# A change to a kernel

A Trainium2 kernel in Tile for eight cores. Each change is traced through the code before it is run; then its result is given, and at the end why.

## The inputs

From the reference program:

~~~python
kernel_name = 'mk_adj_ffn_d1_adj_r2_a2bb0b'
_drawn_inputs = setup_float32
def setup_float32(seed: int=0):
    np.random.seed(seed)
    _w = jnp.asarray
    def _rec_inputs():
        import jax
        import jax.numpy as jnp
        _gk = jax.random.key(0)
        x = -0.0002928 + 1 * jax.random.normal(jax.random.fold_in(_gk, 1), (2048, 256), jnp.float32)
        _w = (1.0 + jnp.arange(2048, dtype=jnp.float32)) ** (-0.5)
        _w = _w / _w.mean()
        _pij = jnp.clip(0.00195312 * _w[:, None] * _w[None, :], 0.0, 1.0)
        _a = jax.random.uniform(jax.random.fold_in(_gk, 2), (2048, 2048)) < _pij
        _a = jnp.logical_or(_a, jnp.eye(2048, dtype=bool))
        _af = _a.astype(jnp.float32)
        _af = _af * jax.random.uniform(jax.random.fold_in(_gk, 3), (2048, 2048), jnp.float32, 0.05, 1)
        adj = _af
        return (x, adj)
    x, adj = _rec_inputs()
    def _L0_gnn_setup():
        import jax, jax.numpy as jnp
        import numpy as np
        N = 4096
        DIN = 256
        DOUT = 256
        key = jax.random.key(0)
        k1, k2, k3 = jax.random.split(key, 3)
        x = jax.random.normal(k1, (N, DIN), dtype=jnp.float32)
        adj = jax.random.uniform(k2, (N, N), dtype=jnp.float32)
        W = jax.random.normal(k3, (DIN, DOUT), dtype=jnp.float32) * (1.0 / np.sqrt(DIN))
        b = jnp.zeros((DOUT,), dtype=jnp.float32)
        return {'x': x, 'adj': adj, 'W': W, 'b': b}
    _L0_gnn_all = _L0_gnn_setup()
    _L0_gnn_in = {k: v for k, v in _L0_gnn_all.items() if k in ('W', 'b')}
    del _L0_gnn_all
    def _L0_ffn_setup():
        import jax, jax.numpy as jnp
        import numpy as np
        TOP_K = 2
        key = jax.random.key(0)
        ks = jax.random.split(key, 4)
        B, S, D, H, E = (2, 2048, 256, 1024, 8)
        scale_in = 1.0 / np.sqrt(D)
        scale_h = 1.0 / np.sqrt(H)
        return {'x': jax.random.normal(ks[0], (B, S, D), dtype=jnp.float32), 'gate_w': jax.random.normal(ks[1], (D, E), dtype=jnp.float32) * scale_in, 'gate_b': jnp.zeros((E,), dtype=jnp.float32), 'w1': jax.random.normal(ks[2], (E, D, H), dtype=jnp.float32) * scale_in, 'b1': jnp.zeros((E, H), dtype=jnp.float32), 'w2': jax.random.normal(ks[3], (E, H, D), dtype=jnp.float32) * scale_h, 'b2': jnp.zeros((E, D), dtype=jnp.float32)}
    _L0_ffn_all = _L0_ffn_setup()
    _L0_ffn_in = {k: v for k, v in _L0_ffn_all.items() if k in ('gate_w', 'gate_b', 'w1', 'b1', 'w2', 'b2')}
    del _L0_ffn_all
    return {'x': x, 'adj': adj, 'L0_gnn_W': _L0_gnn_in['W'], 'L0_gnn_b': _L0_gnn_in['b'], 'L0_ffn_gate_w': _L0_ffn_in['gate_w'], 'L0_ffn_gate_b': _L0_ffn_in['gate_b'], 'L0_ffn_w1': _L0_ffn_in['w1'], 'L0_ffn_b1': _L0_ffn_in['b1'], 'L0_ffn_w2': _L0_ffn_in['w2'], 'L0_ffn_b2': _L0_ffn_in['b2']}
def setup_float32(seed=0):
    import zlib
    import numpy as np
    out = dict(_drawn_inputs(seed))
    spreads = {'L0_gnn_b': (0.0, 0.1),
     'L0_ffn_gate_b': (0.0, 0.1),
     'L0_ffn_b1': (0.0, 0.296),
     'L0_ffn_b2': (0.0, 0.1)}
    factors = {}
    for name, (base, spread) in spreads.items():
        noise = np.random.default_rng([zlib.crc32(name.encode()), seed]).standard_normal(out[name].shape)
        drawn = base * np.exp(spread * noise) if base else spread * noise
        out[name] = jnp.asarray(drawn.astype(out[name].dtype))
    for name, factor in factors.items():
        out[name] = (out[name] * factor).astype(out[name].dtype)
    return out
def setup_inputs():
    return {k: jnp.asarray(v).astype(jnp.bfloat16) for k, v in setup_float32(0).items()}
~~~

## The kernel

This version passes the check below.

~~~python
import contextlib
import types
import concourse.bass as bass
import concourse.tile as tile
from concourse import mybir
from concourse.libnrt import PhysicalAddress, get_dma_mask_from_physical, logical_to_physical_core_id
F32 = mybir.dt.float32
BF = mybir.dt.bfloat16
ALU = mybir.AluOpType
ACTF = mybir.ActivationFunctionType
ENG = mybir.EngineType
P = 128
EPS = 1e-5
C = 104
BIG = 512.0
def input_shard_spec():
    return {"adj": (("core_a", "core_b", "hbm"), None)}
def kernel(tc, ins, outs):
    nc = tc.nc
    x, adj = ins["x"], ins["adj"]
    W, bg = ins["L0_gnn_W"], ins["L0_gnn_b"]
    gw, gb = ins["L0_ffn_gate_w"], ins["L0_ffn_gate_b"]
    w1, b1, w2, b2 = ins["L0_ffn_w1"], ins["L0_ffn_b1"], ins["L0_ffn_w2"], ins["L0_ffn_b2"]
    out = outs[0]
    groups = [list(range(8))]
    pid = nc.scalar.partition_id()
    def after(dma, inst):
        tc.add_manual_dep(dma.ins, inst.ins.name,
                          mybir.DependencyInfo(mybir.DependencyClass.Sync, mybir.DependencyReason.DATA),
                          reason="bulk load behind the exchange")
    def later(inst, first):
        tc.add_manual_dep(inst.ins, first.ins.name,
                          mybir.DependencyInfo(mybir.DependencyClass.NoSync, mybir.DependencyReason.DATA),
                          reason="issue order")
    with tc.sbuf_pool(name="const", bufs=1) as cp, tc.sbuf_pool(name="work", bufs=1) as wp, \
         tc.sbuf_pool(name="rot", bufs=2) as rp, tc.psum_pool(name="ps", bufs=1) as pp:
        def big(shape, dt, name):
            return pp.tile(shape, dt, name=name, tag="w", bufs=3)
        def small(shape, dt, name):
            return pp.tile(shape, dt, name=name, tag="s", bufs=1)
        with tc.manual_schedule(engines={ENG.PE, ENG.DVE, ENG.Activation}):
            cuts = [0, 768, 1280, 1792, 2048]
            adj_sb = [cp.tile([P, 2, cuts[k + 1] - cuts[k]], BF, name=f"adj_sb{k}") for k in range(4)]
            adj_v = adj[:, :].rearrange("(p c) j -> p c j", c=2)
            x_own = cp.tile([P, 2, 256], BF, name="x_own")
            xcuts = [0, 4, 6, 8]
            x_sb = [cp.tile([P, xcuts[k + 1] - xcuts[k], 2, 256], BF, name=f"x_sb{k}") for k in range(3)]
            W_sb = cp.tile([P, 2, 256], BF, name="W_sb")
            for k in range(4):
                nc.sync.dma_start(out=adj_sb[k][:], in_=adj_v[:, :, cuts[k]:cuts[k + 1]])
            nc.scalar.dma_start(out=x_own[:], in_=x[bass.ds(pid * 256, 256), :].rearrange("(p c) d -> p c d", c=2))
            x_v = x[:, :].rearrange("(r p c) d -> p r c d", r=8, c=2)
            w1_sb = cp.tile([P, 8, 2, 1024], BF, name="w1_sb")
            w2_sb = cp.tile([P, 8, 8, 256], BF, name="w2_sb")
            for k in range(3):
                if k == 2:
                    nc.sync.dma_start(out=W_sb[:], in_=W[:, :].rearrange("(c p) n -> p c n", p=P))
                x_load = nc.sync.dma_start(out=x_sb[k][:], in_=x_v[:, xcuts[k]:xcuts[k + 1]])
            idb = cp.tile([P, P], BF, name="idb")
            idf = cp.tile([P, P], F32, name="idf")
            tri = cp.tile([P, P], BF, name="tri")
            iota = cp.tile([P, C], F32, name="iota")
            ones_b = cp.tile([P, 256], BF, name="ones_b")
            eps_t = cp.tile([P, 1], F32, name="eps_t")
            junk = wp.tile([P, 4], F32, name="junk")
            own = cp.tile([P, 2, 256], BF, name="own")
            near = cp.tile([P, 2, 256], BF, name="near")
            far = [cp.tile([P, 6, 256], BF, name=f"far{c}") for c in range(2)]
            nc.vector.memset(ones_b[:], 1.0)
            nc.vector.memset(eps_t[:], EPS)
            bg_sb = cp.tile([P, 256], BF, name="bg_sb")
            b1_sb = cp.tile([P, P], BF, name="b1_sb")
            b2_sb = cp.tile([P, 256], BF, name="b2_sb")
            gate = cp.tile([P, 2, P], BF, name="gate")
            rankp = cp.tile([P, 2, P], BF, name="rankp")
            slot_id = cp.tile([P, 1], F32, name="slot_id")
            nc.vector.memset(bg_sb[:], 0.0)
            nc.vector.memset(b1_sb[:], 0.0)
            nc.vector.memset(b2_sb[:], 0.0)
            nc.vector.memset(gate[:], 0.0)
            nc.vector.memset(near[:], 0.0)
            for c in range(2):
                nc.vector.memset(far[c][:], 0.0)
            nc.scalar.activation(out=junk[:, 0:1], in_=eps_t[:], func=ACTF.Sqrt)
            nc.gpsimd.memset(idb[:], 0.0)
            nc.gpsimd.affine_select(out=idb[:], in_=idb[:], compare_op=ALU.not_equal, fill=1.0, base=0,
                                    pattern=[[-1, P]], channel_multiplier=1)
            nc.gpsimd.memset(idf[:], 0.0)
            nc.gpsimd.affine_select(out=idf[:], in_=idf[:], compare_op=ALU.not_equal, fill=1.0, base=0,
                                    pattern=[[-1, P]], channel_multiplier=1)
            nc.gpsimd.dma_start(out=bg_sb[0:1], in_=bg[:].unsqueeze(0))
            gw_sb = cp.tile([P, 2, 8], BF, name="gw_sb")
            nc.gpsimd.dma_start(out=gw_sb[:], in_=gw[:, :].rearrange("(c p) n -> p c n", p=P))
            gb_sb = cp.tile([P, 8], BF, name="gb_sb")
            nc.gpsimd.dma_start(out=gb_sb[:], in_=gb[:].partition_broadcast(P))
            nc.gpsimd.dma_start(out=b1_sb[0:64], in_=b1[:, :].rearrange("e (c p) -> (e c) p", p=P))
            nc.gpsimd.dma_start(out=b2_sb[0:8], in_=b2[:, :])
            mv = wp.tile([P, 2, 2], F32, name="mv")
            st = wp.tile([P, 2, 6], F32, name="st")
            rn = wp.tile([P, 3, 2], F32, name="rn")
            part = wp.tile([P, 2, 4], F32, name="part")
            sd = wp.tile([P, 2], F32, name="sd")
            junk3 = [[wp.tile([P, cuts[q + 1] - cuts[q]], BF, name=f"junk3_{c}{q}") for q in range(4)] for c in range(2)]
            rs = wp.tile([P, 2], F32, name="rs")
            junk2 = wp.tile([P, 768], BF, name="junk2")
            adjT = cp.tile([P, 16, 256], BF, name="adjT")
            warm = pp.tile([P, 512], F32, name="warm", tag="a0")
            nc.vector.memset(rn[:, 2], 1.0)
            def heat(n, into=None):
                for _ in range(n):
                    nc.tensor.matmul((into or warm)[:, 0:256], lhsT=ones_b[:, 0:P], rhs=ones_b[:], start=True, stop=True)
            tps = {}
            def flip(k0, n):
                for k in range(k0, k0 + n):
                    if k % 4 == 0:
                        tps[k // 4] = big([P, 4, 256], BF, "tp") if k < 12 else pp.tile([P, 4, 256], BF, name="tp", tag="y", bufs=2)
                    r, cj = k // 2, k % 2
                    q = max(i for i in range(4) if cuts[i] <= r * 256)
                    lo = r * 256 - cuts[q]
                    for ci in range(2):
                        nc.tensor.transpose(tps[k // 4][:, k % 4, ci * P:(ci + 1) * P], adj_sb[q][:, ci, lo + cj:lo + 256:2], idb[:])
            def rowsum(out, q, c):
                n = cuts[q + 1] - cuts[q]
                nc.vector.tensor_scalar(out=junk3[c][q][:], in0=adj_sb[q][:, c], scalar1=1.0, scalar2=0.0, op0=ALU.mult, op1=ALU.add,
                                        accum_out=out)
            def rowpart(q):
                n = cuts[q + 1] - cuts[q]
                rowsum(part[:, 0, q:q + 1], q, 0)
                nc.scalar.activation(out=junk2[:, 0:n], in_=adj_sb[q][:, 1], func=ACTF.Copy, accum_out=part[:, 1, q:q + 1])
            heat(13)
            flip(0, 6)
            rowpart(0)
            flip(6, 4)
            rowpart(1)
            for c in range(2):
                nc.vector.bn_stats(out=st[:, c], in_=x_own[:, c])
            for c in range(2):
                nc.vector.bn_aggr(out=mv[:, c], in_=st[:, c])
            flip(10, 4)
            rowpart(2)
            nc.scalar.activation(out=sd[:], in_=mv[:, :, 1], func=ACTF.Sqrt, bias=eps_t[:])
            flip(14, 2)
            for c in range(2):
                rowsum(part[:, c, 3:4], 3, c)
            nc.vector.tensor_reduce(out=rs[:], in_=part[:], axis=mybir.AxisListType.X, op=ALU.add)
            nc.vector.reciprocal(rn[:, 0], sd[:])
            posm = wp.tile([P, 2], F32, name="posm")
            pre = wp.tile([P, 2], F32, name="pre")
            sq = wp.tile([P, 2], F32, name="sq")
            dinv = wp.tile([P, 2], F32, name="dinv")
            rnm = wp.tile([P, 3, 2], F32, name="rnm")
            scal = wp.tile([P, 3, 2], F32, name="scal")
            nc.vector.tensor_scalar(out=pre[:], in0=rs[:], scalar1=1.2e-38, scalar2=None, op0=ALU.max)
            nc.vector.scalar_tensor_tensor(out=rn[:, 1], in0=mv[:, :, 0], scalar=-1.0, in1=rn[:, 0], op0=ALU.mult, op1=ALU.mult)
            nc.scalar.copy(adjT[:, 0:2], tps[0][:, 0:2])
            nc.scalar.activation(out=sq[:], in_=pre[:], func=ACTF.Sqrt)
            nc.scalar.copy(adjT[:, 2:4], tps[0][:, 2:4])
            nc.scalar.copy(adjT[:, 4:6], tps[1][:, 0:2])
            nc.vector.tensor_scalar(out=posm[:], in0=rs[:], scalar1=0.0, scalar2=None, op0=ALU.is_gt)
            near_ready = nc.vector.tensor_tensor(out=rnm[:], in0=rn[:], in1=posm[:].unsqueeze(1).broadcast_to([P, 3, 2]), op=ALU.mult)
            nc.vector.reciprocal(dinv[:], sq[:])
            nc.vector.tensor_tensor(out=scal[:], in0=rnm[:], in1=dinv[:].unsqueeze(1).broadcast_to([P, 3, 2]), op=ALU.mult)
            after(x_load, near_ready)
            for kind, e in [(k, e) for e in range(6) for k in "12"] + [("1", 6), ("1", 7), ("2", 6), ("2", 7)]:
                if kind == "1":
                    w_load = nc.sync.dma_start(out=w1_sb[:, e], in_=w1[e].rearrange("(c p) h -> p c h", p=P))
                else:
                    w_load = nc.sync.dma_start(out=w2_sb[:, e], in_=w2[e].rearrange("(c p) d -> p c d", p=P))
                later(w_load, x_load)
            ab = wp.tile([P, 8, 2, 2], F32, name="ab")
            with tc.collective(replica_groups=groups, shared_outs=[ab[:]], sems=1) as cc:
                cc.remote_dma_broadcast_einops(ab[:].rearrange("p r k c -> p r (k c)"), scal[:, 0:2].rearrange("p k c -> p (k c)"),
                                               remote_sem=cc.sems[0], repeat="R p f -> S p R f")
                cc.wait_inc(cc.sems[0], 16, acquire=[ab[:]])
            nc.gpsimd.memset(tri[:], 1.0)
            nc.gpsimd.affine_select(out=tri[:], in_=tri[:], compare_op=ALU.is_gt, fill=0.0, base=0,
                                    pattern=[[1, P]], channel_multiplier=-1)
            nc.gpsimd.affine_select(out=tri[:], in_=tri[:], compare_op=ALU.not_equal, fill=-BIG, base=0,
                                    pattern=[[-1, P]], channel_multiplier=1)
            nc.gpsimd.memset(rankp[:], 0.0)
            nc.gpsimd.iota(slot_id[:], pattern=[[0, 1]], base=0, channel_multiplier=1,
                           allow_small_or_imprecise_dtypes=True)
            nc.gpsimd.iota(iota[:], pattern=[[1, C]], base=-int(BIG), channel_multiplier=0,
                                 allow_small_or_imprecise_dtypes=True)
            heat(9)
            sT_ps = small([6, P], F32, "sT_ps")
            nc.tensor.transpose(sT_ps[:], scal[:].rearrange("p k c -> p (k c)"), idf[:])
            sup = [[None] * 2, [big([P, P], F32, f"supB{dc}") for dc in range(2)]]
            u_ps = [pp.tile([P, 256], F32, name="u_ps0", tag="y", bufs=2), big([P, 256], F32, "u_ps1")]
            def seed(ci):
                nc.tensor.matmul(u_ps[ci][:], lhsT=idb[:], rhs=x_own[:, ci], start=True, stop=False)
                nc.tensor.matmul(u_ps[ci][:], lhsT=ones_b[:, 0:P], rhs=bg_sb[:], start=False, stop=False)
            seed(0)
            mine = wp.tile([6, P], F32, name="mine")
            nc.scalar.copy(mine[:], sT_ps[:])
            nc.scalar.copy(adjT[:, 6:8], tps[1][:, 2:4])
            dB = cp.tile([P, 2, P], F32, name="dB")
            seed(1)
            dB_ps = small([P, 2, P], F32, "dB_ps")
            for ci in range(2):
                nc.tensor.matmul(dB_ps[:, ci], lhsT=idf[0:6, 4 + ci:5 + ci].broadcast_to([6, P]), rhs=mine[:], start=True, stop=True)
            nc.vector.tensor_copy(adjT[:, 8:12], tps[2][:])
            nc.vector.tensor_copy(adjT[:, 12:14], tps[3][:, 0:2])
            xs = cp.tile([P, 16, 256], BF, name="xs")
            sup[0] = [pp.tile([P, P], F32, name=f"supA{dc}", tag=f"a{dc}") for dc in range(2)]
            second = iter(range(16))
            def prop(ci, k, dcs=(0, 1)):
                for dc in dcs:
                    nc.tensor.matmul(sup[ci][dc][:], lhsT=xs[:, k, dc * P:(dc + 1) * P], rhs=adjT[:, k, ci * P:(ci + 1) * P],
                                     start=(k == 0), stop=(k == 15))
            for k in range(16):
                r, c = k // 2, k % 2
                q = max(i for i in range(3) if xcuts[i] <= r)
                a_, b_ = ab[:, r, 0, c:c + 1], ab[:, r, 1, c:c + 1]
                if k % 3 == 2:
                    nc.scalar.activation(out=xs[:, k], in_=x_sb[q][:, r - xcuts[q], c], func=ACTF.Identity, scale=a_, bias=b_)
                else:
                    nc.vector.tensor_scalar(out=xs[:, k], in0=x_sb[q][:, r - xcuts[q], c], scalar1=a_, scalar2=b_,
                                                     op0=ALU.mult, op1=ALU.add)
                if k == 1:
                    nc.vector.tensor_copy(adjT[:, 14:16], tps[3][:, 2:4])
                if k == 2:
                    nc.scalar.copy(dB[:], dB_ps[:])
                prop(0, k)
                for _ in range({2: 2, 3: 1, 6: 1, 9: 1, 12: 1}.get(k, 0)):
                    prop(1, next(second))
            warm2 = pp.tile([P, 256], F32, name="warm2", tag="y", bufs=2)
            supT = wp.tile([P, 2, 2, P], BF, name="supT")
            x1b = wp.tile([P, 2, 256], BF, name="x1b")
            mv2 = wp.tile([P, 2, 2], F32, name="mv2")
            st2 = wp.tile([P, 2, 6], F32, name="st2")
            x1T = wp.tile([P, 2, 2, P], BF, name="x1T")
            gmean = wp.tile([P, 8], F32, name="gmean")
            gcf = wp.tile([P, 2, 8], F32, name="gcf")
            ghl = wp.tile([P, 2, 2, 8], BF, name="ghl")
            std = wp.tile([P, 2], F32, name="std")
            r2 = wp.tile([P, 2], F32, name="r2")
            nmr = wp.tile([P, 1], F32, name="nmr")
            hr2 = wp.tile([P, 2], F32, name="hr2")
            lg = wp.tile([P, 2, 8], F32, name="lg")
            m8 = wp.tile([P, 2, 8], F32, name="m8")
            selb = wp.tile([P, 2, 8], BF, name="selb")
            hb = wp.tile([P, 2, 256], BF, name="hb")
            nm = wp.tile([P, 2], F32, name="nm")
            th = wp.tile([P, 2, 8], F32, name="th")
            def scaled(ci):
                for dc in range(2):
                    nc.vector.tensor_tensor(out=supT[:, ci, dc], in0=sup[ci][dc][:], in1=dB[:, ci], op=ALU.mult)
            def update(ci, dcs):
                for dc in dcs:
                    nc.tensor.matmul(u_ps[ci][:], lhsT=supT[:, ci, dc], rhs=W_sb[:, dc], start=False, stop=(dc == 1))
            def updated(ci):
                nc.vector.tensor_tensor(out=x1b[:, ci], in0=u_ps[ci][:], in1=x_own[:, ci], op=ALU.max)
            def flipped(ci, ps):
                for dc in range(2):
                    nc.tensor.transpose(ps[:, dc], x1b[:, ci, dc * P:(dc + 1) * P], idb[:])
                nc.scalar.copy(x1T[:, ci], ps[:])
            def stats(ci):
                nc.vector.bn_aggr(out=mv2[:, ci], in_=st2[:, ci])
                nc.scalar.activation(out=std[:, ci:ci + 1], in_=mv2[:, ci, 1:2], func=ACTF.Sqrt, bias=eps_t[:])
            def logits(ci, ps):
                for n, (hl, dc) in enumerate([(0, 0), (0, 1), (1, 0), (1, 1)]):
                    nc.tensor.matmul(ps[:], lhsT=x1T[:, ci, dc], rhs=ghl[:, hl, dc], start=(n == 0), stop=(n == 3))
            gsum_ps = small([P, 8], F32, "gsum_ps")
            for dc in range(2):
                nc.tensor.matmul(gsum_ps[:], lhsT=ones_b[:, 0:P], rhs=gw_sb[:, dc], start=(dc == 0), stop=(dc == 1))
            nc.scalar.mul(gmean[:], gsum_ps[:], -1.0 / 256)
            nc.gpsimd.tensor_tensor(out=gcf[:], in0=gw_sb[:], in1=gmean[:].unsqueeze(1).broadcast_to([P, 2, 8]), op=ALU.add)
            nc.gpsimd.tensor_copy(ghl[:, 0], gcf[:])
            nc.gpsimd.tensor_tensor(out=ghl[:, 1], in0=gcf[:], in1=ghl[:, 0], op=ALU.subtract)
            scaled(0)
            rest = list(second)
            for dc in range(2):
                for k in rest:
                    prop(1, k, (dc,))
            scaled(1)
            update(0, (0, 1))
            updated(0)
            update(1, (0, 1))
            b1T_ps = pp.tile([P, P], BF, name="b1T_ps", tag="y", bufs=2)
            nc.tensor.transpose(b1T_ps[:], b1_sb[:], idb[:])
            heat(1, into=warm2)
            updated(1)
            flipped(0, small([P, 2, P], BF, "x1T0_ps"))
            for ci in range(2):
                nc.vector.bn_stats(out=st2[:, ci], in_=x1b[:, ci])
            acc = [pp.tile([P, 256], F32, name=f"acc{ci}", tag=f"a{ci}") for ci in range(2)]
            nc.tensor.matmul(acc[0][:], lhsT=idb[:], rhs=x1b[:, 0], start=True, stop=False)
            flipped(1, big([P, 2, P], BF, "x1T1_ps"))
            lg_ps = [small([P, 8], F32, "lg0_ps"), big([P, 8], F32, "lg1_ps")]
            logits(0, lg_ps[0])
            nc.tensor.matmul(acc[1][:], lhsT=idb[:], rhs=x1b[:, 1], start=True, stop=False)
            heat(1, into=warm2)
            stats(0)
            stats(1)
            logits(1, lg_ps[1])
            heat(7, into=warm2)
            b1T = cp.tile([P, 64], F32, name="b1T")
            nc.scalar.copy(b1T[:], b1T_ps[:, 0:64])
            for ci in range(2):
                if ci == 1:
                    nc.vector.reciprocal(r2[:, 0:1], std[:, 0:1])
                nc.vector.scalar_tensor_tensor(out=lg[:, ci], in0=gb_sb[:], scalar=std[:, ci:ci + 1], in1=lg_ps[ci][:],
                                               op0=ALU.mult, op1=ALU.add)
            for ci in range(2):
                nc.vector.max(out=m8[:, ci], in_=lg[:, ci])
            nc.vector.scalar_tensor_tensor(out=nmr[:], in0=mv2[:, 0, 0:1], scalar=-1.0, in1=r2[:, 0:1], op0=ALU.mult, op1=ALU.mult)
            nc.vector.tensor_tensor(out=selb[:], in0=lg[:], in1=m8[:, :, 1:2].broadcast_to([P, 2, 8]), op=ALU.is_ge)
            nc.scalar.activation(out=hb[:, 0], in_=x1b[:, 0], func=ACTF.Identity, scale=r2[:, 0:1], bias=nmr[:])
            rk_ps = small([P, 3, 8], F32, "rk_ps")
            nc.tensor.matmul(rk_ps[:, 0], lhsT=tri[:], rhs=selb[:, 0], start=True, stop=True)
            nc.tensor.matmul(rk_ps[:, 1], lhsT=ones_b[:, 0:P], rhs=selb[:, 0], start=True, stop=False)
            nc.tensor.matmul(rk_ps[:, 1], lhsT=tri[:], rhs=selb[:, 1], start=False, stop=True)
            nc.vector.reciprocal(r2[:, 1:2], std[:, 1:2])
            nc.vector.tensor_scalar(out=hb[:, 1], in0=x1b[:, 1], scalar1=mv2[:, 1, 0:1], scalar2=r2[:, 1:2],
                                    op0=ALU.subtract, op1=ALU.mult)
            nc.scalar.activation(out=junk[:, 1:2], in_=eps_t[:], func=ACTF.Gelu)
            heat(2, into=warm2)
            nc.gpsimd.tensor_scalar(out=hr2[:], in0=r2[:], scalar1=0.5, scalar2=None, op0=ALU.mult)
            pairs = wp.tile([P, 2, P, 2], BF, name="pairs")
            def experts(tag, slots, gater):
                return types.SimpleNamespace(tag=tag, slots=slots, gater=gater, iota=iota, Pm={}, Pg={}, xd={}, g1s={}, ygs={}, yTs={},
                                             PT=cp.tile([slots, 8, 2, P], BF, name=f"{tag}PT"))
            m = experts("", C, nc.gpsimd)
            def onehot(e0, e1):
                n = e1 - e0
                pm = cp.tile([P, 2, n, m.slots], BF, name=f"{m.tag}Pm{e0}")
                for e in range(e0, e1):
                    m.Pm[e] = (pm, e - e0)
                nc.vector.tensor_tensor(out=pm[:], in0=rk_sb[:, 0:2, e0:e1].unsqueeze(3).broadcast_to([P, 2, n, m.slots]),
                                        in1=m.iota[:].unsqueeze(1).unsqueeze(1).broadcast_to([P, 2, n, m.slots]), op=ALU.is_equal)
            def dispatch(e0, e1, dve):
                n = e1 - e0
                xd_ps = big([P, 2, n, m.slots], F32, "xd_ps") if e0 > 1 and e1 != 4 else pp.tile([P, 2, n, m.slots], F32, name="xd_ps", tag="y", bufs=2)
                for dc in range(2):
                    for ci in range(2):
                        nc.tensor.matmul(xd_ps[:, dc], lhsT=hb[:, ci, dc * P:(dc + 1) * P], rhs=m.Pm[e0][0][:, ci],
                                         start=(ci == 0), stop=(ci == 1))
                xg = cp.tile([P, 2, n, m.slots], BF, name=f"{m.tag}xd{e0}")
                for e in range(e0, e1):
                    m.xd[e] = (xg, e - e0)
                if dve:
                    nc.vector.tensor_copy(xg[:], xd_ps[:])
                else:
                    nc.scalar.copy(xg[:], xd_ps[:])
            def half1(e, hp):
                if hp == 0:
                    m.g1s[e] = rp.tile([P, 8, m.slots], BF, name=m.tag + "g1", bufs=4)
                h_ps = big([P, 4, m.slots], F32, "h_ps")
                for hh in range(4):
                    hc = 4 * hp + hh
                    for dc in range(2):
                        nc.tensor.matmul(h_ps[:, hh], lhsT=w1_sb[:, e, dc, hc * P:(hc + 1) * P],
                                         rhs=m.xd[e][0][:, dc, m.xd[e][1]], start=(dc == 0), stop=(dc == 1))
                hpre = rp.tile([P, 4, m.slots], F32, name=m.tag + "hpre", bufs=3)
                nc.vector.tensor_tensor(out=hpre[:], in0=h_ps[:],
                                        in1=b1T[:, e * 8 + 4 * hp:e * 8 + 4 * hp + 4].unsqueeze(2).broadcast_to([P, 4, m.slots]),
                                        op=ALU.add)
                nc.scalar.activation(out=m.g1s[e][:, 4 * hp:4 * hp + 4], in_=hpre[:], func=ACTF.Gelu)
            def layer1(e):
                half1(e, 0)
                half1(e, 1)
            def rows(e):
                y_ps = pp.tile([m.slots, 256], F32, name="y_ps", tag="y", bufs=2)
                for hc in range(8):
                    nc.tensor.matmul(y_ps[:], lhsT=m.g1s[e][:, hc], rhs=w2_sb[:, e, hc], start=(hc == 0), stop=(hc == 7))
                return y_ps
            def evac(e, y_ps, dve=True):
                yg = m.ygs[e] = rp.tile([m.slots, 256], BF, name=m.tag + "yg", bufs=5)
                if dve:
                    nc.vector.tensor_copy(yg[:], y_ps[:])
                else:
                    nc.scalar.copy(yg[:], y_ps[:])
            def columns(e, dve=False):
                y_ps = pp.tile([P, 2, m.slots], F32, name="yT_ps", tag="y", bufs=2)
                for dc in range(2):
                    for hc in range(8):
                        nc.tensor.matmul(y_ps[:, dc], lhsT=w2_sb[:, e, hc, dc * P:(dc + 1) * P], rhs=m.g1s[e][:, hc],
                                         start=(hc == 0), stop=(hc == 7))
                yT = m.yTs[e] = rp.tile([P, 2, m.slots], BF, name="yT", bufs=3)
                if dve:
                    nc.vector.tensor_copy(yT[:], y_ps[:])
                else:
                    nc.scalar.copy(yT[:], y_ps[:])
            def turned(e, dve=True):
                y_ps = pp.tile([m.slots, 2, P], BF, name="y_ps", tag="y", bufs=2)
                for dc in range(2):
                    nc.tensor.transpose(y_ps[:, dc], m.yTs[e][:, dc], idb[:])
                evac(e, y_ps[:].rearrange("s c d -> s (c d)"), dve)
            def gated(e0, e1):
                pg = cp.tile([P, 2, e1 - e0, m.slots], BF, name=f"{m.tag}Pg{e0}")
                for e in range(e0, e1):
                    m.Pg[e] = (pg, e - e0)
                m.gater.tensor_tensor(out=pg[:], in0=m.Pm[e0][0][:], in1=gate[:, :, e0:e1].unsqueeze(3).broadcast_to([P, 2, e1 - e0, m.slots]),
                                       op=ALU.mult)
            def combine(e):
                for ci in range(2):
                    nc.tensor.matmul(acc[ci][:], lhsT=m.PT[:, e, ci], rhs=m.ygs[e][:], start=False, stop=False)
            def slots(e0):
                PT_ps = big([m.slots, 4, 2, P], BF, "PT_ps")
                for e in range(4):
                    for ci in range(2):
                        nc.tensor.transpose(PT_ps[:, e, ci], m.Pg[e0 + e][0][:, ci, m.Pg[e0 + e][1]], idb[:])
                nc.vector.tensor_copy(m.PT[:, e0:e0 + 4], PT_ps[:])
            rk_sb = rk_ps
            den = wp.tile([P, 2, 8], F32, name="den")
            rec = wp.tile([P, 2, 8], F32, name="rec")
            top = wp.tile([P, 1], F32, name="top")
            topi = wp.tile([P, 1], mybir.dt.int32, name="topi")
            ex = wp.tile([P, 2, 8], F32, name="ex")
            sm = wp.tile([P, 2], F32, name="sm")
            rsm = wp.tile([P, 2], F32, name="rsm")
            onehot(0, 1)
            onehot(1, 2)
            onehot(2, 3)
            dispatch(0, 1, True)
            nc.vector.scalar_tensor_tensor(out=nm[:], in0=m8[:, :, 0], scalar=-0.5, in1=r2[:], op0=ALU.mult, op1=ALU.mult)
            dispatch(1, 2, False)
            for ci in range(2):
                nc.scalar.activation(out=th[:, ci], in_=lg[:, ci], func=ACTF.Tanh, bias=nm[:, ci:ci + 1],
                                     scale=hr2[:, ci:ci + 1])
            onehot(3, 4)
            dispatch(2, 3, True)
            half1(0, 0)
            for ci in range(2):
                nc.tensor.matmul(rk_ps[:, 2], lhsT=ones_b[:, 0:P], rhs=selb[:, ci], start=(ci == 0), stop=(ci == 1))
            half1(0, 1)
            nc.vector.tensor_reduce(out=top[:], in_=rk_ps[:, 2], axis=mybir.AxisListType.X, op=ALU.max)
            nc.vector.tensor_copy(topi[:], top[:])
            nc.vector.tensor_scalar(out=den[:], in0=th[:], scalar1=-1.0, scalar2=1.0, op0=ALU.mult, op1=ALU.add)
            nc.vector.reciprocal(rec[:], den[:])
            nc.vector.scalar_tensor_tensor(out=ex[:], in0=th[:], scalar=1.0, in1=rec[:], op0=ALU.add, op1=ALU.mult)
            dispatch(3, 4, False)
            half1(1, 0)
            nc.vector.tensor_reduce(out=sm[:], in_=ex[:], axis=mybir.AxisListType.X, op=ALU.add)
            half1(1, 1)
            nc.vector.reciprocal(rsm[:], sm[:])
            for ci in range(2):
                nc.vector.scalar_tensor_tensor(out=gate[:, ci].rearrange("p (q c) -> p q c", q=4)[:, :, 0:8],
                                               in0=ex[:, ci].unsqueeze(1).broadcast_to([P, 4, 8]), scalar=rsm[:, ci:ci + 1],
                                               in1=selb[:, ci].unsqueeze(1).broadcast_to([P, 4, 8]), op0=ALU.mult, op1=ALU.mult)
            for ci in range(2):
                nc.vector.tensor_scalar(out=rankp[:, ci].rearrange("p (q c) -> p q c", q=4)[:, :, 0:8],
                                        in0=rk_ps[:, ci].unsqueeze(1).broadcast_to([P, 4, 8]), scalar1=BIG, scalar2=None, op0=ALU.add)
            onehot(4, 6)
            y0 = rows(0)
            half1(2, 0)
            half1(2, 1)
            evac(0, y0, dve=False)
            y1 = rows(1)
            layer1(3)
            onehot(6, 8)
            dispatch(4, 6, False)
            evac(1, y1, dve=False)
            pairs_ps = big([P, 2, 2, P], BF, "pairs_ps")
            for n, src in enumerate([rankp, gate]):
                for ci in range(2):
                    nc.tensor.transpose(pairs_ps[:, n, ci], src[:, ci], idb[:])
            nc.scalar.copy(pairs[:].rearrange("p c t k -> p k c t"), pairs_ps[:])
            columns(2, True)
            dispatch(6, 8, False)
            def spread(e):
                both = rp.tile([P, 256, 2], BF, name="both", bufs=2)
                nc.vector.stream_shuffle(out=both[:].rearrange("p t k -> p (t k)").bitcast(F32),
                                         in_=pairs[:].rearrange("p c t k -> p (c t k)").bitcast(F32), mask=[e] * 32)
                nc.vector.scalar_tensor_tensor(out=m.PT[:, e].rearrange("s c t -> s (c t)"), in0=both[0:C, :, 0], scalar=slot_id[0:C],
                                               in1=both[0:C, :, 1], op0=ALU.is_equal, op1=ALU.mult)
            for e in range(4, 7):
                half1(e, 0)
                if e == 4:
                    spread(0)
                turned(e - 2)
                half1(e, 1)
                if e == 6:
                    most = nc.values_load(topi[0:1, 0:1], engines=(ENG.PE, ENG.DVE, ENG.Activation),
                                          skip_runtime_bounds_check_because="compared only")
                    half1(7, 0)
                columns(e - 1, True)
                for k in {4: (1, 2, 3), 5: (4, 5, 6), 6: (7,)}[e]:
                    spread(k)
                if e == 6:
                    half1(7, 1)
                if e > 4:
                    for k in {5: (0, 1, 2), 6: (3, 4)}[e]:
                        combine(k)
            turned(5)
            evac(6, rows(6), False)
            combine(5)
            def finish():
                yl = rp.tile([C, 2, P], BF, name="yl", bufs=1)
                yl_ps = [pp.tile([C, P], F32, name="yl_ps", tag="y", bufs=2) for _ in range(2)]
                for dh in range(2):
                    for hc in range(8):
                        nc.tensor.matmul(yl_ps[dh][:], lhsT=m.g1s[7][:, hc], rhs=w2_sb[:, 7, hc, dh * P:(dh + 1) * P], start=(hc == 0), stop=(hc == 7))
                    if dh == 0:
                        nc.vector.tensor_copy(yl[:, 0], yl_ps[0][:])
                    else:
                        nc.scalar.copy(yl[:, 1], yl_ps[1][:])
                combine(6)
                for ci in range(2):
                    nc.tensor.matmul(acc[ci][:], lhsT=pairs[:, ci, :, 1], rhs=b2_sb[:], start=False, stop=False)
                for ci in range(2):
                    for dh in range(2):
                        nc.tensor.matmul(acc[ci][:, dh * P:(dh + 1) * P], lhsT=m.PT[:, 7, ci], rhs=yl[:, dh], start=False, stop=(dh == 1))
                nc.scalar.copy(own[:, 0], acc[0][:])
                nc.vector.tensor_copy(own[:, 1], acc[1][:])
            with tc.If(most <= C, preferred_fallthrough_block=True) as fits:
                finish()
            with fits.Else():
                first_pass, lo, width = m, C, 32
                while lo < 256:
                    with (tc.If(most > lo) if lo > C else contextlib.nullcontext()):
                        m = experts(f"o{width}", width, nc.vector)
                        m.iota = cp.tile([P, width], F32, name=f"iota{width}")
                        nc.vector.tensor_scalar(out=m.iota[:], in0=iota[:, 0:width],
                                                scalar1=float(lo), scalar2=None, op0=ALU.add)
                        for e in range(0, 8, 2):
                            onehot(e, e + 2)
                            gated(e, e + 2)
                            dispatch(e, e + 2, e % 4 == 0)
                        slots(0)
                        slots(4)
                        for e in range(8):
                            layer1(e)
                            evac(e, rows(e))
                            if e > 0:
                                combine(e - 1)
                        combine(7)
                    lo += width
                    width = min(C, 256 - lo)
                m = first_pass
                finish()
            pieces = [(0, 2), (2, 4), (4, 6)]
            with tc.collective(replica_groups=groups, shared_outs=[near[:], far[0][:], far[1][:]], sems=7) as cc:
                for arm in tc.SwitchCoreId([ENG.Pool]):
                    me = arm.pa.phys
                    rank = arm.logical % 8
                    base = arm.logical - rank
                    phys = [logical_to_physical_core_id(base + r, arm.node_id_4) for r in range(8)]
                    assert phys[rank] == me
                    masks = [get_dma_mask_from_physical(p, phys[0]) for p in phys]
                    engines = [bin(m).count("1") for m in masks]
                    dst = PhysicalAddress.from_phys(phys[0], node_id=arm.pa.node_id)
                    to = dict(pid=dst.pnc, routing_id=dst.rid, dma_engine_mask=masks[rank])
                    if rank == 1:
                        cc.remote_dma(near[:], own[:], remote_sem=cc.sems[6], **to)
                    elif rank > 1:
                        n = (rank - 2) // 2
                        for c in range(2):
                            cc.remote_dma(far[c][:, rank - 2], own[:, c], remote_sem=cc.sems[3 * c + n], **to)
                    else:
                        cc.wait_entry_barrier(synchronizes=[])
                        cc.wait_inc(cc.sems[6], engines[1], acquire=[near[:]])
                        for c in range(2):
                            for n, (lo, hi) in enumerate(pieces):
                                cc.wait_inc(cc.sems[3 * c + n], sum(engines[lo + 2:hi + 2]), acquire=[far[c][:, lo:hi]])
            out_v = out[:, :].rearrange("(r p c) d -> p r c d", r=8, c=2)
            nc.sync.dma_start(out=out_v[:, 0], in_=own[:])
            nc.scalar.dma_start(out=out_v[:, 1], in_=near[:])
            for c in range(2):
                for n, (lo, hi) in enumerate(pieces):
                    eng = nc.sync if (3 * c + n) % 2 == 0 else nc.scalar
                    eng.dma_start(out=out_v[:, lo + 2:hi + 2, c], in_=far[c][:, lo:hi])
~~~

## The check

Each version is built for the chip and then run in the instruction-level simulator with its race detector on. The run must end, and the outputs must be finite and agree with the reference within bounds. A version can fail by a data race, a semaphore race, a deadlock, NaN or inf, wrong values, a read of memory that it has not written, or a refusal by the build. The simulator fills memory that was never written with NaN and refuses most reads of bytes that still belong to an earlier tile. Tile gives a tile its slot at its first write; tiles of one tag take their slots in the order in which the code first writes them, while other ready work may be reordered; a deadlock over slots is found when the kernel is built.

## Change 1, to the kernel above

~~~diff
--- before.py
+++ after.py
@@ -448,41 +448,46 @@
             half1(2, 1)
             evac(0, y0, dve=False)
             y1 = rows(1)
-            layer1(3)
-            onehot(6, 8)
-            dispatch(4, 6, False)
-            evac(1, y1, dve=False)
             pairs_ps = big([P, 2, 2, P], BF, "pairs_ps")
             for n, src in enumerate([rankp, gate]):
                 for ci in range(2):
                     nc.tensor.transpose(pairs_ps[:, n, ci], src[:, ci], idb[:])
             nc.scalar.copy(pairs[:].rearrange("p c t k -> p k c t"), pairs_ps[:])
-            columns(2, True)
-            dispatch(6, 8, False)
             def spread(e):
-                both = rp.tile([P, 256, 2], BF, name="both", bufs=2)
+                both = rp.tile([P, 256, 2], BF, name="both", bufs=4)
                 nc.vector.stream_shuffle(out=both[:].rearrange("p t k -> p (t k)").bitcast(F32),
                                          in_=pairs[:].rearrange("p c t k -> p (c t k)").bitcast(F32), mask=[e] * 32)
-                nc.vector.scalar_tensor_tensor(out=m.PT[:, e].rearrange("s c t -> s (c t)"), in0=both[0:C, :, 0], scalar=slot_id[0:C],
-                                               in1=both[0:C, :, 1], op0=ALU.is_equal, op1=ALU.mult)
+                to = m.PT[:, e].rearrange("s c t -> s (c t)")
+                if e < 5:
+                    hit = rp.tile([C, 256], BF, name="hit", bufs=2)
+                    nc.gpsimd.tensor_tensor(out=hit[:], in0=both[0:C, :, 0], in1=slot_id[0:C].broadcast_to([C, 256]), op=ALU.is_equal)
+                    nc.gpsimd.tensor_tensor(out=to, in0=hit[:], in1=both[0:C, :, 1], op=ALU.mult)
+                else:
+                    nc.vector.scalar_tensor_tensor(out=to, in0=both[0:C, :, 0], scalar=slot_id[0:C],
+                                                   in1=both[0:C, :, 1], op0=ALU.is_equal, op1=ALU.mult)
+            layer1(3)
+            onehot(6, 8)
+            dispatch(4, 6, False)
+            evac(1, y1, dve=False)
+            spread(0)
+            columns(2)
+            dispatch(6, 8, False)
+            spread(1)
             for e in range(4, 7):
                 half1(e, 0)
-                if e == 4:
-                    spread(0)
-                turned(e - 2)
+                spread(2 * e - 6)
                 half1(e, 1)
+                spread(2 * e - 5)
+                turned(e - 2, False)
                 if e == 6:
                     most = nc.values_load(topi[0:1, 0:1], engines=(ENG.PE, ENG.DVE, ENG.Activation),
                                           skip_runtime_bounds_check_because="compared only")
                     half1(7, 0)
-                columns(e - 1, True)
-                for k in {4: (1, 2, 3), 5: (4, 5, 6), 6: (7,)}[e]:
-                    spread(k)
+                columns(e - 1)
                 if e == 6:
                     half1(7, 1)
-                if e > 4:
-                    for k in {5: (0, 1, 2), 6: (3, 4)}[e]:
-                        combine(k)
+                for k in {4: (0,), 5: (1, 2), 6: (3, 4)}[e]:
+                    combine(k)
             turned(5)
             evac(6, rows(6), False)
             combine(5)
~~~

### Trace

1. The diff, in order.
- `pairs_ps` (tag `w`), its four transposes and the copy into `pairs` move ahead of `layer1(3)`.
- `both` goes from `bufs=2` to 4.
- For `e < 5`, `spread` uses a new tile `hit` ([C, 256] BF, `bufs=2`) and two `nc.gpsimd.tensor_tensor`; for e ≥ 5 it keeps the vector form.
- `spread(0)` and `spread(1)` come before the loop, the rest at `2 * e - 6` and `2 * e - 5`.
- `columns` and `turned` evacuate on ScalarE; `turned` follows the second half.
- `combine(0)` moves to e = 4, and 1 and 2 to e = 5.

2. Does the moved pair block read written bytes? Its sources are `rankp` and `gate`. Both were memset, and the `gate[:, ci]...` and `rankp[:, ci]...` vector writes are printed before `onehot(4, 6)`, hence before `y0 = rows(0)`. The transposes come after `y1 = rows(1)`. The four fill 2·2·128 bf16 = 1024 bytes, and `nc.scalar.copy(pairs...)` reads all of them. `pairs` is fully written.

3. Tag `w` holds 3 slots. First writes around the move: h(1,1), h(2,0), h(2,1), pairs_ps, h(3,0), h(3,1), xd46, xd68, h(4,0). `pairs_ps` takes h(1,1)'s slot, released by a vector add queued long before. xd46 takes the slot of `pairs_ps`, released by the ScalarE copy.

ScalarE's order is Gelu(2,0), Gelu(2,1), evac 0, pairs copy, Gelu(3,0), Gelu(3,1), xd46 copy, evac 1, yT2 copy, xd68 copy. The pairs copy stands ahead of everything that needs xd46. xd68 takes h(3,0)'s slot and h(4,0) takes h(3,1)'s; both are freed by adds that VectorE issues before `onehot(6, 8)`. No wait points backwards.

4. Tag `y` holds 2 slots: y0, y1, yT2, turned 2, yT3, turned 3, yT4, turned 4, yT5, turned 5, y6, yl, yl. yT2 needs y0 evacuated (evac 0, earlier on ScalarE). Turned 2 needs y1 evacuated (evac 1, ahead of the yT2 copy).

In trip e = 4, PE runs h(4,0), h(4,1), turned 2, columns 3, combine 0. ScalarE runs the two Gelus, evac 2 and the yT3 copy. Columns 3 needs the slot of yT2, copied before the loop. Trip 6 has h(6,0), h(6,1), turned 4, `half1(7, 0)`, columns 5, `half1(7, 1)`, combines 3 and 4, with matching ScalarE order. It closes.

5. Rotating SBUF tiles. `g1` has 4 slots: expert 4 takes 0's after `rows(0)`, 5 takes 1's after `rows(1)`, 6 takes 2's after `columns(2)`, and 7 takes 3's after `columns(3)` in trip 4. `yT` has 3: columns 5 takes that of expert 2, whose reader `turned(2)` ran in trip 4. `yg` has 5: experts 0 to 4 fill them, `turned(5)` takes expert 0's after `combine(0)` in trip 4, and `evac(6, ...)` takes expert 1's after `combine(1)` in trip 5. All readers precede.

6. Are all eight spreads present, each ahead of its combine? 0 and 1 are before the loop; e = 4 gives 2, 3; e = 5 gives 4, 5; e = 6 gives 6, 7. Combines: 0 in trip 4; 1, 2 in trip 5; 3, 4 in trip 6; 5 after the loop; 6 and the last expert in `finish()`. `yg` 2 comes from `turned(2)` in trip 4 and `yg` 4 from `turned(4)` in trip 6, ahead of their combines. The set is complete and none repeats.

7. `both` with 4 slots: spreads 0 to 3 take fresh ones. Spread 4 takes 0's, whose last reader is the second GpSimd multiply, so VectorE waits on GpSimd. Can GpSimd in turn wait on later VectorE work? Its inputs for spread 0 are `both` from an earlier shuffle and `slot_id`, from an iota near the start. Its outputs are `hit`, used by GpSimd alone, and `PT[:, 0]`, fresh. No cycle arises. Spreads 5 to 7 take the slots of 1, 2 and 3 alike.

The sends of GpSimd's later collective need `own`, written after every combine, so they cannot be ready ahead of the spreads.

8. Does moving the reader to another engine open a race? `both` is written through a `bitcast(F32)` view and read by GpSimd as bf16 at step 2. The accesses name the same tile bytes, and Tile makes semaphores from tile access history. The same kind of cross-engine pair already exists in `pairs`, written as bf16 by ScalarE and read bitcast by VectorE.

`hit` passes from GpSimd to GpSimd. The Trainium skill (GPSIMD Engine Reference) warns that consecutive Pool instructions do not order different cores. Here both instructions cover partitions 0 to 103, so each core reads its own partitions, and Tile tracks the dependency besides.

9. Operands. Every GpSimd operand is in SBUF, so the PSUM prohibition is untouched. `slot_id[0:C]` is [104, 1] float32, broadcast with step 0; mixing bf16 and float32 inputs on this engine already occurs in the `gcf` add with `gmean`. The second bf16 column starts 2 bytes in, an element-aligned address. Is `is_equal` accepted in this instruction on GpSimd? The Trainium skill does not say; comparison inside GpSimd's `affine_select` is the nearest printed use. A small residual doubt remains.

10. Values. The comparison gives 1 or 0, exact in bf16, and times the bf16 gate that gives the gate or 0, the same as the fused form. Ranks of selected rows below 104 are exact; unselected ones sit at 512 or more and match no slot. The fallback rebinds `m` after the spreads and restores it before `finish()`, so `PT` of the first pass is meant throughout.

11. Accumulation. `acc` opened with `start=True` on identity matmuls before any combine, in banks of its own (tags `a0`, `a1`). Earlier combines only add, with `start=False`, on one engine. Order alters rounding only.

12. Space: `both` grows by 2·1024 bytes and `hit` adds 2·512, so 3 KiB per partition. The large tiles (64 KiB of weights and roughly 90 KiB of the rest) leave tens of KiB.

13. Weighing: slots, tags and producers all close. The riskiest new access is the GpSimd read of `both` with its slot reuse by the shuffle of spread 4. It closes because that shuffle waits on a GpSimd multiply whose inputs were all issued earlier. What remains is the acceptance of `is_equal` on GpSimd. The forecast is a pass.

Verdict before the run: it passes the check (chance of passing: 84 in 100).

### Result

The version was refused by the build.

~~~text
AssertionError: tensor_tensor on nc.gpsimd: is_equal with in0 dt.bfloat16, in1 dt.float32 and out dt.bfloat16 has no Pool-engine datapath: with a floating-point out the Pool engine runs only pow, or add, subtract and mult on floating-point inputs (neuron-cc: NCC_IBIR766 "the Pool engine only supports pow/add/subtract/mult for float TensorTensor", or NCC_IXCG966 / NCC_IXCG083 when in0 is a 32- or 64-bit integer); use nc.vector.tensor_tensor
~~~

## Trying a fix

The build refuses a Pool `tensor_tensor` with `is_equal`, bf16 `in0`, float32 `in1` and bf16 `out`. These are the first GpSimd line of `spread` for `e < 5`: `both[0:C, :, 0]`, `slot_id` and `hit`. Change 1 added that line; step 9 left the point as a doubt. With a floating-point output, Pool here runs only pow, add, subtract and mult, so another input dtype would not help. The repair computes the 0 or 1 on VectorE, which the message names, with `slot_id[0:C]` as the scalar, as the line for `e >= 5` already has it. The second GpSimd line multiplies bf16 by bf16 and stays on Pool, so the change keeps its split. The other executed Pool `tensor_tensor` lines, for `gcf` and `ghl`, are an add and a subtract on floats.

~~~diff
--- before.py
+++ after.py
@@ -461,5 +461,5 @@
                 if e < 5:
                     hit = rp.tile([C, 256], BF, name="hit", bufs=2)
-                    nc.gpsimd.tensor_tensor(out=hit[:], in0=both[0:C, :, 0], in1=slot_id[0:C].broadcast_to([C, 256]), op=ALU.is_equal)
+                    nc.vector.tensor_scalar(out=hit[:], in0=both[0:C, :, 0], scalar1=slot_id[0:C], scalar2=None, op0=ALU.is_equal)
                     nc.gpsimd.tensor_tensor(out=to, in0=hit[:], in1=both[0:C, :, 1], op=ALU.mult)
                 else:
~~~

The refused pair of engine and operation is gone, and Pool keeps only a float mult. The new wait is on `hit` with 2 slots: VectorE's compare in spread 2 waits for the Pool multiply of spread 0, and so on to spread 4. Each such multiply needs only earlier VectorE writes, so no cycle arises. Space is unchanged and the values stay exact. What remains is a second fault that the early refusal hid, in the moved slots or evacuations. Chance of passing: 88 in 100.

The patched version was refused by the build.

~~~text
ValueError: Not enough space for pool "rot" with 44.71875 kb per partition, max_allocated=0 in MemoryType.SB. There was 42.46875 kb per partition left
Pool allocated at kernel.py:36
~~~

### A second try, on top of the first

The first fault is gone; another that it hid shows: SBUF space, which step 12 wrongly passed. Pool `rot` needs 44.71875 KiB, 45792 bytes, and 42.46875 remain, so 2.25 are missing. In bytes, the first pass takes `g1` 6656, `hpre` 4992, `yg` 2560, `yT` 1248, `both` 4096, `hit` 1024 and `yl` 512. The fallback's names of their own, for widths 32, 104 and 16, take 6144, 14208 and 4352. Change 1 added 3 KiB: 2048 bytes of `both` and 1024 of `hit`. The repair must free 2.25 KiB. Each fallback `yg` has 5 slots of 512 bytes, although `combine(e - 1)` follows `evac(e, rows(e))`. Three slots suffice there and free 3072 bytes; `both` and `hit` keep the depth that the change gave them.

~~~diff
--- before.py
+++ after.py
@@ -367,5 +367,5 @@
                 return y_ps
             def evac(e, y_ps, dve=True):
-                yg = m.ygs[e] = rp.tile([m.slots, 256], BF, name=m.tag + "yg", bufs=5)
+                yg = m.ygs[e] = rp.tile([m.slots, 256], BF, name=m.tag + "yg", bufs=3 if m.tag else 5)
                 if dve:
                     nc.vector.tensor_copy(yg[:], y_ps[:])
~~~

`rot` falls to 42720 bytes, 41.71875 KiB, which leaves 0.75 KiB of the 42.46875. In the fallback, expert e takes the `yg` slot of e - 3, and `combine(e - 3)` is printed one trip earlier, so no wait points backwards. The first pass keeps 5 slots, since its tag is empty. The byte count matches the message exactly. What remains is a later fault in the moved slots or a race that the two refusals hid. Chance of passing: 88 in 100.

The patched version passed the check.

The run confirms that both refusals are gone; the patched version was not run on a chip, and no run shows whether the fallback arm ran. The patch cures the fault for the check, but gives up the comparison on GpSimd: only the multiply moved. The forecast's "one trip earlier" is false: `combine(e - 3)` runs in trip e - 2, two before `evac(e, rows(e))`. The fallback's `g1`, 4 slots, could be cut instead.

## Why change 1 failed

The deciding rule comes from the first message: a Pool `tensor_tensor` with a floating-point output accepts only a short list of arithmetic operations, and a comparison is not among them. Before the change the comparison was the first operation of `nc.vector.scalar_tensor_tensor`, on VectorE, where this rule does not apply.

The second refusal follows another rule: a pool's space is the sum over its tags, which in `rot` are the tile names, of `bufs` times the largest tile of the tag. Names that carry `m.tag` count once more for each fallback width, although the fallback may not be taken.

On a chip. The build refuses this version, so no program exists and nothing reaches a chip.

The trace in hindsight. Step 9 reached the place and asked the right question, "Is `is_equal` accepted in this instruction on GpSimd?", then let `affine_select` stand as "the nearest printed use". That is another instruction and says nothing of `tensor_tensor`. Sorting the executed Pool `tensor_tensor` calls by operation would have shown only add and subtract, so `is_equal` was new. Step 13 named this doubt and still forecast a pass.

Step 12 is false. "tens of KiB" does not hold: `rot` alone had 0.75 KiB to spare before the change, and the change added 3 KiB. Its "roughly 90 KiB of the rest" is too low as well, since `rot` comes on top of about 100 KiB of other `const` and `work` tiles. Counting every `name=m.tag + ...` tile once per fallback width would have shown how full that pool was.

Step 1 has two slips without consequence. Only `combine(0)` moves to an earlier trip, since combines 1 and 2 already stood at e = 5 before the diff. And `turned(5)` after the loop keeps its default `dve=True`, so it still evacuates on VectorE.

To carry over. When an elementwise operation moves from VectorE to GpSimd, check the ALU operation together with the instruction form and dtypes: by this message a float-output `tensor_tensor` there takes add, subtract, mult or pow, and no comparison. When a change adds buffers, sum the whole pool, with the tiles of every branch and every generated name.
